# A change to a kernel

A Trainium2 kernel in raw Bass for eight cores. Each change is traced through the code before it is run; then its result is given, and at the end why.

## The inputs

From the reference program:

~~~python
kernel_name = 'mk_macaron_d1_jaxref_1024_bb3f45'
def setup_inputs(seed: int = 0):
    np.random.seed(seed)
    _w = jnp.asarray
    def _L0_attn_setup():
        import jax, jax.numpy as jnp
        import numpy as np
        B, S, E, H = (4, 4096, 1024, 16)
        D = E // H
        def _xavier(key, out_f, in_f):
            lim = float(np.sqrt(6.0 / (in_f + out_f)))
            return jax.random.uniform(key, (out_f, in_f), jnp.float32, -lim, lim)
        def _feature_map(t):
            return jax.nn.elu(t) + 1.0
        key = jax.random.key(seed)
        ks = jax.random.split(key, 9)
        x = jax.random.normal(ks[0], (B, S, E), jnp.float32)
        Wq = _xavier(ks[1], E, E)
        Wk = _xavier(ks[2], E, E)
        Wv = _xavier(ks[3], E, E)
        Wo = _xavier(ks[4], E, E)
        bq = jnp.zeros((E,), jnp.float32)
        bk = jnp.zeros((E,), jnp.float32)
        bv = jnp.zeros((E,), jnp.float32)
        bo = jnp.zeros((E,), jnp.float32)
        return {'x': x, 'Wq': Wq, 'bq': bq, 'Wk': Wk, 'bk': bk, 'Wv': Wv, 'bv': bv, 'Wo': Wo, 'bo': bo}
    _L0_attn_in = _L0_attn_setup()
    def _L0_ffn_setup():
        import jax, jax.numpy as jnp
        import numpy as np
        DIM = 1024
        MOE_HID = 512
        SHARED_HID = 2048
        N_EXPERTS = 16
        TOP_K = 2
        NORM_TOPK_PROB = True
        key = jax.random.key(seed)
        ks = jax.random.split(key, 9)
        s = 0.02
        x = jax.random.normal(ks[0], (2, 1024, DIM), dtype=jnp.float32)
        Wg = jax.random.normal(ks[1], (N_EXPERTS, DIM), dtype=jnp.float32) * s
        We_gate = jax.random.normal(ks[2], (N_EXPERTS, MOE_HID, DIM), dtype=jnp.float32) * s
        We_up = jax.random.normal(ks[3], (N_EXPERTS, MOE_HID, DIM), dtype=jnp.float32) * s
        We_down = jax.random.normal(ks[4], (N_EXPERTS, DIM, MOE_HID), dtype=jnp.float32) * s
        Ws_gate = jax.random.normal(ks[5], (SHARED_HID, DIM), dtype=jnp.float32) * s
        Ws_up = jax.random.normal(ks[6], (SHARED_HID, DIM), dtype=jnp.float32) * s
        Ws_down = jax.random.normal(ks[7], (DIM, SHARED_HID), dtype=jnp.float32) * s
        Wsg = jax.random.normal(ks[8], (1, DIM), dtype=jnp.float32) * s
        return {'x': x, 'Wg': Wg, 'We_gate': We_gate, 'We_up': We_up, 'We_down': We_down, 'Ws_gate': Ws_gate, 'Ws_up': Ws_up, 'Ws_down': Ws_down, 'Wsg': Wsg}
    _L0_ffn_in = _L0_ffn_setup()
    _d = {
        "L0_attn_x": _L0_attn_in["x"],
        "L0_attn_Wq": _L0_attn_in["Wq"],
        "L0_attn_bq": _L0_attn_in["bq"],
        "L0_attn_Wk": _L0_attn_in["Wk"],
        "L0_attn_bk": _L0_attn_in["bk"],
        "L0_attn_Wv": _L0_attn_in["Wv"],
        "L0_attn_bv": _L0_attn_in["bv"],
        "L0_attn_Wo": _L0_attn_in["Wo"],
        "L0_attn_bo": _L0_attn_in["bo"],
        "L0_ffn_Wg": _L0_ffn_in["Wg"],
        "L0_ffn_We_gate": _L0_ffn_in["We_gate"],
        "L0_ffn_We_up": _L0_ffn_in["We_up"],
        "L0_ffn_We_down": _L0_ffn_in["We_down"],
        "L0_ffn_Ws_gate": _L0_ffn_in["Ws_gate"],
        "L0_ffn_Ws_up": _L0_ffn_in["Ws_up"],
        "L0_ffn_Ws_down": _L0_ffn_in["Ws_down"],
        "L0_ffn_Wsg": _L0_ffn_in["Wsg"],
    }
    _x0 = _d["L0_attn_x"]
    _d["L0_attn_x"] = jax.random.normal(jax.random.fold_in(jax.random.key(seed), 1), (8, 2048, 1024), dtype=_x0.dtype)
    del _x0
    return _d
~~~

## The kernel

This version passes the check below. Parts that the changes do not touch are left out, as marked.

~~~python
import numpy as np
from contextlib import ExitStack
import concourse.bass as bass
import concourse.mybir as mybir
from concourse.bass_utils import run_bass_kernel_spmd
F32 = mybir.dt.float32
BF16 = mybir.dt.bfloat16
I32 = mybir.dt.int32
AF = mybir.ActivationFunctionType
ALU = mybir.AluOpType
AX = mybir.AxisListType
D = 1024
T = 2048
NTT = T // 128
NC = D // 128
NEXP = 16
HID = 512
SHID = 2048
NSTR = 3
NR = 48
PER = NR // NSTR
# ... lines 22 to 69 stand in the diff
    Wa = nc.dram_tensor("Wa", [4, 128, NC * D], F32, kind="ExternalInput")
    bq_c = nc.dram_tensor("bq_c", [128, NC], F32, kind="ExternalInput")
    b_r = nc.dram_tensor("b_r", [3, D], F32, kind="ExternalInput")
    wg_c = nc.dram_tensor("wg_c", [128, NC * 17], F32, kind="ExternalInput")
    We = [nc.dram_tensor(f"We{c}", [NEXP * 128, 4096], F32, kind="ExternalInput") for c in range(3)]
# ... lines 75 to 80 stand in the diff
        def sb(name, shape, dtype, at=None):
            n = int(np.prod(shape[1:])) * (2 if dtype == BF16 else 4)
            off = top[0] if at is None else at
            if at is None:
                top[0] = off + (n + 31) // 32 * 32
            return nc.alloc_sbuf_tensor_at(name, shape, dtype, offset=off)
        def sem(name):
            return ctx.enter_context(nc.semaphore(name))
        x_sb = sb("x_sb", [128, NTT, D], F32)
        xnT = sb("xnT", [128, NC, T], BF16)
        o_w3 = top[0]
        wst = [sb(f"wst{s}", [128, 3, 4096], BF16) for s in range(NSTR)]
        o_sl = top[0]
        slab = sb("slab", [128, 3, 2048], BF16)
        o_hts = top[0]
        hTs = sb("hTs", [128, 2, 2, 512], BF16)
        o_sg = top[0]
        sg = sb("sg", [128, 2, 512], BF16)
        o_y = top[0]
# ... lines 100 to 105 stand in the diff
        hT_r = sb("hT_r", [128, 4, 128], BF16)
        ident = sb("ident", [128, 128], BF16)
# ... lines 108 to 119 left out
        wts = sb("wts", [128, 3, NTT], F32)
# ... lines 121 to 131 left out
        den = sb("den", [128, 2, 16], F32)
        KVb = sb("KVb", [128, 8, 130], BF16)
# ... lines 134 to 142 stand in the diff
        wk = sb("wk", [128, NC, D], BF16, o_w3 + 49152)
        bk2 = sb("bk2", [2, D], BF16, o_sl)
# ... lines 145 to 166 left out
        pb = [ctx.enter_context(nc.psum_tensor(f"pb{i}", [128, 512], F32)) for i in range(8)]
        pT6 = pb[6][:, :].bitcast(BF16)
        pT7 = pb[7][:, :].bitcast(BF16)
# ... lines 170 to 173 left out
        s_w = [[sem(f"w{s}{c}_loaded") for c in range(3)] for s in range(NSTR)]
        s_sl = [sem(f"slab_loaded{c}") for c in range(3)]
# ... lines 176 to 185 stand in the diff
        p_xg = sem("rows_zeroed")
# ... lines 187 to 191 left out
        e_g = sem("gate_mm")
        e_u = sem("up_mm")
        e_h = sem("h_transposed")
        e_d = sem("down_mm")
# ... lines 196 to 222 left out
        d_h = sem("h_done")
        d_ht = sem("hT_copied")
        d_ad = sem("x_plus_shared")
        d_c0 = sem("x_plus_first")
        d_cb = sem("x_plus_second")
# ... lines 228 to 239 left out
        def lg_ap(bank, b):
            return pb[bank][:, b * 68:(b + 1) * 68]
        def lg_bank(f, b):
            return 6 if f == FFN2 and b < 2 else 7
        def sw(f, k):
            return 16 * (f * PER + k // NSTR + 1)
# ... lines 246 to 256 stand in the diff
                i = l * NTT + t
# ... lines 258 to 273 left out
            def rank(f):
# ... lines 275 to 291 left out
            def aux(f, n, j):
                for kind, a in AUX[f].get((n, j), []):
                    if kind == "ln":
                        ln_tile(LN_F1 if f == FFN1 else LN_F2, a)
                    elif kind == "lg":
                        logits(f, a)
                    elif kind == "rank":
                        rank(f)
# ... lines 300 to 307 stand in the diff
                    e.wait_ge(s_ga[slot(k)], 16 * (f * 12 + k // 4 + 1))
                    for kc in range(NC):
                        m = e.transpose(pT6[:, kc * 128:(kc + 1) * 128], xg[slot(k)][:, kc * 128:(kc + 1) * 128],
# ... lines 311 to 319 stand in the diff
                    for kc in range(4):
                        m = e.transpose(pT7[:, kc * 128:(kc + 1) * 128], h_r[:, kc * 128:(kc + 1) * 128],
# ... lines 322 to 350 stand in the diff
                                     wst[a % NSTR][:, 2, kc * 1024 + o * 512: kc * 1024 + o * 512 + 512],
                                     start=(kc == 0), stop=(kc == 3))
                    m.then_inc(e_d, 1)
# ... lines 354 to 374 stand in the diff
                            if b == 0 and hc == 0:
                                slab_in(f, a, 0)
                            e.wait_ge(a_sg, i + hc)
                            for kc in range(NC):
                                m = e.matmul(pb[0][:, :], w[:, 0, kc * 256 + hc * 128: kc * 256 + hc * 128 + 128],
                                             xcol(kc, b * 512, 512), start=(kc == 0), stop=(kc == NC - 1))
                            m.then_inc(e_g, 1)
# ... lines 382 to 387 left out
                            e.wait_ge(d_h, i + hc)
# ... lines 389 to 391 left out
                            m.then_inc(e_u, 1)
# ... lines 393 to 397 left out
                    else:
                        e.wait_ge(a_xt, f * NR + a + 1)
                        e.wait_ge(s_w[a % NSTR][0], sw(f, a))
# ... lines 401 to 405 left out
                        m.then_inc(e_g, 1)
                        h_T(f, n)
                        down_s(f, n - 1, 0, 4)
                        e.wait_ge(s_w[a % NSTR][1], sw(f, a))
                        e.wait_ge(d_h, i)
# ... lines 411 to 414 left out
                        m.then_inc(e_u, 1)
# ... lines 416 to 425 left out
            e.wait_ge(a_sg, N_G)
            e.wait_ge(d_h, N_G)
            e.wait_ge(a_y, 2 * NR)
            e.wait_ge(d_ad, 256)
            e.wait_ge(d_ht, NR)
# ... lines 431 to 540 left out
        def _(e):
# ... lines 542 to 568 left out
            def aux(f, n, j):
                for kind, a in AUX[f].get((n, j), []):
                    if kind == "ln":
                        ln_copy(LN_F1 if f == FFN1 else LN_F2, a)
            def silu(i):
                e.wait_ge(e_g, i + 1)
                if i >= 2:
# ... lines 576 to 593 stand in the diff
                        aux(f, n, 1)
# ... lines 595 to 598 left out
                        if n in LG_UNIT[f]:
                            tanh_z(f, LG_UNIT[f][n])
                        if a == 1 and b == 0:
                            tanh_d(f)
                    if f == FFN1 and kind == "S" and a == 0 and b < 2:
                        std(LN_F1, b + 2)
                        for t in range(4 * b + 8, 4 * b + 12):
                            norm(LN_F1, t)
# ... lines 607 to 614 stand in the diff
                    if f == FFN1 and kind == "S" and a == 7 and b == 3:
# ... lines 616 to 618 left out
                    if kind == "R":
                        y_copy(f, n - 1)
            for t in range(NTT):
                e.dma_start(x_sb[:, t, :], x_in[t * 128:(t + 1) * 128, :]).then_inc(s_x[t], 16)
# ... lines 623 to 635 left out
            for t in range(NTT):
                for n in range(2):
# ... lines 638 to 641 left out
                    else:
                        e.wait_ge(d_h, N_G)
                    e.activation(ek[:, n, :], pb[n][:, :], AF.Exp, bias=neg1[:, :]).then_inc(a_ek, 1)
                for n in range(2):
# ... lines 646 to 648 left out
                    e.activation(Vp[t % 2][:, 8 * n:8 * n + 8, 0:64],
                                 pb[2 + n][:, :].rearrange("p (h c) -> p h c", c=64), AF.Copy).then_inc(a_v, 1)
# ... lines 651 to 656 left out
            def q_act(i):
# ... lines 658 to 664 left out
                e.activation(eq[:, i % 2, :], pb[i % 2][:, :], AF.Exp, bias=bqs[:, qc:qc + 1]).then_inc(a_eq, 1)
                e.activation(rq[:, i % 2, :], pb[i % 2][:, :], AF.Relu, bias=bqs[:, qc:qc + 1]).then_inc(a_rq, 1)
# ... lines 667 to 689 left out
        def _(e):
            def stats(l, t):
# ... lines 692 to 694 left out
                if l == LN_AT:
                    e.wait_ge(d_cb, t + 1)
# ... lines 697 to 700 left out
                for c in range(2):
                    e.bn_stats(bst[:, t % 4, 6 * c:6 * c + 6], x_sb[:, t, c * 512:(c + 1) * 512]).then_inc(d_st, 1)
# ... lines 703 to 723 left out
            def sig(f, b):
                e.wait_ge(a_tz, f * 4 + b + 1)
                if f:
                    e.wait_ge(d_ad, 256)
                e.tensor_scalar(wts[:, 2, 4 * b:4 * b + 4], thz[:, 4 * b:4 * b + 4], 0.25, 0.25,
                                op0=ALU.mult, op1=ALU.add).then_inc(d_sig, 1)
# ... lines 730 to 750 left out
            def top_second(f):
# ... lines 752 to 763 left out
                e.tensor_tensor(M[:, :, :], oh1[:, :, :], oh2[:, :, :], op=ALU.add).then_inc(d_g, 1)
# ... lines 765 to 767 left out
            cnt, end, st = gv[:, 3, :], gv[:, 0, :], gv[:, 1, :]
# ... lines 769 to 772 left out
            def weight_rows(f):
# ... lines 774 to 779 left out
                e.tensor_scalar(cnt, cnt, BIG, None, op0=ALU.add).then_inc(d_g, 1)
                e.wait_ge(d_g, g + 15)
                e.tensor_scalar(cnt, cnt, BIG, 1.0, op0=ALU.subtract, op1=ALU.max).then_inc(d_g, 1)
# ... lines 783 to 788 left out
                e.scalar_tensor_tensor(st, cnt, -1.0, end, op0=ALU.mult, op1=ALU.add).then_inc(d_g, 1)
                e.tensor_tensor(cmp[:, :, :], bass.AP(gv, 0, [[64, 128], [0, 48], [1, 16]]),
                                bass.AP(io48, 0, [[48, 128], [1, 48], [0, 16]]), op=ALU.is_le).then_inc(d_g, 1)
# ... lines 792 to 794 left out
                e.tensor_scalar(wf, ej, 128.0, pcol[:, :], op0=ALU.mult, op1=ALU.add).then_inc(d_g, 1)
                e.tensor_tensor(m3[:, :, 1:16], e3[:, :, 1:16], e3[:, :, 0:15], op=ALU.is_equal).then_inc(d_g, 1)
                e.wait_ge(d_g, g + 23)
                e.scalar_tensor_tensor(w3[:, :, 1:16], m3[:, :, 1:16], 4096.0, w3[:, :, 1:16],
                                       op0=ALU.mult, op1=ALU.add).then_inc(d_g, 1)
                e.wait_ge(d_g, g + 24)
                if f:
                    e.wait_ge(s_w[2][2], 256)
                e.tensor_copy(wli[:, :], wf).then_inc(d_g, 1)
            def slots(f):
# ... lines 805 to 807 left out
                e.scalar_tensor_tensor(gt2[:, :, :], bass.AP(gv, 16, [[64, 128], [0, 16], [1, 16]]), 128.0, rkp,
                                       op0=ALU.mult, op1=ALU.add).then_inc(d_g, 1)
# ... lines 810 to 817 left out
            def split_slots(f):
                g = f * NGATE
                e.wait_ge(d_g, g + 30)
                e.tensor_scalar(tl, sl, 1.0 / 128, -0.49609375, op0=ALU.mult, op1=ALU.add).then_inc(d_g, 1)
                e.wait_ge(d_g, g + 31)
                e.tensor_scalar(tl, tl, BIG, None, op0=ALU.add).then_inc(d_g, 1)
# ... lines 824 to 826 left out
                e.scalar_tensor_tensor(rr, tl, -128.0, sl, op0=ALU.mult, op1=ALU.add).then_inc(d_g, 1)
                e.wait_ge(a_td, f + 1)
                if f:
                    e.wait_ge(d_cb, NTT)
                e.tensor_scalar(wts[:, 0, :], thd[:, :], 0.25, 0.25, op0=ALU.mult, op1=ALU.add).then_inc(d_g, 1)
                e.tensor_scalar(wts[:, 1, :], thd[:, :], -0.25, 0.25, op0=ALU.mult, op1=ALU.add).then_inc(d_g, 1)
            def tile_hot(f):
# ... lines 834 to 837 left out
                e.tensor_tensor(Bf[:, :, 2, :], bass.AP(io48, 0, [[48, 128], [0, 32], [1, 48]]),
                                bass.AP(gs, 32, [[96, 128], [1, 32], [0, 48]]), op=ALU.is_equal).then_inc(d_g, 1)
# ... lines 840 to 855 left out
            def indices(f):
# ... lines 857 to 860 left out
                e.tensor_copy(ixs[:, :, :].rearrange("p a j -> p (a j)"), pb[7][:, 0:144]).then_inc(d_g, 1)
# ... lines 862 to 866 left out
                e.scalar_tensor_tensor(tk, tk, -128.0, em, op0=ALU.add, op1=ALU.add).then_inc(d_g, 1)
# ... lines 868 to 872 left out
                e.scalar_tensor_tensor(em, ixs[:, 2, :], 2048.0, tk, op0=ALU.mult, op1=ALU.add).then_inc(d_g, 1)
# ... lines 874 to 917 stand in the diff
                            e.wait_ge(d_at, 8 * b + 8)
# ... lines 919 to 954 stand in the diff
                        add_shared(f, n - 1, 0, 4)
# ... lines 956 to 959 left out
                    if n in LG_UNIT[f] and not (f == FFN2 and LG_UNIT[f][n] == 2):
# ... lines 961 to 972 left out
                    if n in LG_UNIT[f]:
                        sig(f, LG_UNIT[f][n])
                    if f == FFN1 and a == 0 and b < 2:
                        for t in range(4 * b + 8, 4 * b + 12):
                            stats(LN_F1, t)
# ... lines 978 to 983 stand in the diff
                    stats(LN_F1, t)
                scales(LN_F1, b)
            ffn(FFN1)
            for t in range(NTT):
                for n in range(2):
# ... lines 989 to 992 left out
                    else:
                        e.wait_ge(e_d, N_D)
# ... lines 995 to 1009 left out
            def q_feat(i):
# ... lines 1011 to 1014 left out
                if blk < 2 and qc == 0:
                    e.wait_ge(d_cb, NTT)
                e.scalar_tensor_tensor(QT[blk % 2][:, qc, :], eq[:, i % 2, :], 1.0, rq[:, i % 2, :],
                                       op0=ALU.min, op1=ALU.add).then_inc(d_q, 1)
            for i in range(NC):
                q_feat(i)
            for t in range(NTT):
# ... lines 1022 to 1040 left out
                if t:
                    for n in range(2):
                        xs = x_sb[:, t - 1, n * 512:(n + 1) * 512]
                        e.wait_ge(e_wo, 2 * (t - 1) + n + 1)
                        e.tensor_tensor(xs, xs, pb[(5, 7)[n]][:, :], op=ALU.add).then_inc(d_at, 1)
# ... lines 1046 to 1048 left out
                if t in (10, 14):
                    logits_copy(FFN2, (t - 10) // 4)
                    sig(FFN2, (t - 10) // 4)
            for n in range(2):
                xs = x_sb[:, NTT - 1, n * 512:(n + 1) * 512]
                e.wait_ge(e_wo, 2 * (NTT - 1) + n + 1)
                e.tensor_tensor(xs, xs, pb[(5, 7)[n]][:, :], op=ALU.add).then_inc(d_at, 1)
# ... lines 1056 to 1063 stand in the diff
            r_x = e.to_reg(T - 1)
            r_y = e.to_reg(2 * T - 1)
            def shared(dst, sems, g, c):
                e.dma_start(dst[:, c, :], Ws[g * 128:(g + 1) * 128, c * 2048:(c + 1) * 2048]).then_inc(sems[c], 16)
            e.dma_start(wg[:, :, :].rearrange("p c g -> p (c g)"), wg_c[:, :]).then_inc(s_wg, 16)
            shared(slab, s_sl, 0, 0)
# ... lines 1070 to 1094 left out
            shared(slab, s_sl, 0, 2)
            e.wait_ge(s_x[13], 16)
            for c in range(3):
                shared(slab1, s_sl1, 1, c)
# ... lines 1099 to 1109 stand in the diff
                j = (k % NSTR) * PER + k // NSTR
                if k >= 4:
                    e.wait_ge(e_x, f * NR + k - 3)
                e.indirect_dma_start(
                    out=xg[slot(k)][:, :], out_offset=None, in_=xnd[:, :],
                    in_offset=bass.IndirectOffsetOnAxis(ap=gat[:, j:j + 1], axis=0),
                    bounds_check=r_x, oob_is_err=False).then_inc(s_ga[slot(k)], 16)
            def scatter(f, k):
                j = (k % NSTR) * PER + k // NSTR
                e.wait_ge(a_y, f * 2 * NR + 2 * k + 2)
                e.indirect_dma_start(
                    out=ypair[:, :], out_offset=bass.IndirectOffsetOnAxis(ap=sca[:, j:j + 1], axis=0),
                    in_=y[k % 3][:, :], in_offset=None,
                    bounds_check=r_y, oob_is_err=False).then_inc(s_sc[k % 3], 16)
            def paced(f, k, c):
                m = 3 * k + c - 3
# ... lines 1126 to 1147 stand in the diff
                        e.wait_ge(d_g, f * NGATE + G_IX)
                        for j in range(4):
                            e.memset(xg[j][:, :], 0.0).then_inc(p_xg, 1)
                        e.wait_ge(p_xg, 4 * (f + 1))
# ... lines 1152 to 1158 stand in the diff
                    if kind == "R":
                        if a + 4 < NR:
                            gather(f, a + 4)
                        if a + NSTR < NR:
                            e.wait_ge(e_g, i + 1)
                            paced(f, a + NSTR, 0)
                            weights(f, a + NSTR, 0)
# ... lines 1166 to 1178 stand in the diff
                e.wait_ge(e_d, N_D)
                e.memset(bk2[:, :], 1.0).then_inc(p_at, 1)
                for j in range(2):
                    e.memset(Vp[j][:, :, 64:65], 1.0).then_inc(p_at, 1)
                e.wait_ge(p_at, 3)
# ... lines 1184 to 1205 stand in the diff
        @block.sync
        def _(e):
# ... lines 1208 to 1211 left out
            def load_pair(f, t):
                if t == 0:
                    for j in range(3):
# ... lines 1215 to 1238 stand in the diff
def _stage(inputs):
# ... lines 1240 to 1250 left out
    We = []
    for k in ("gate", "up", "down"):
        w = arr(f"L0_ffn_We_{k}")
        We.append(c(np.concatenate([rows(w[i]) for i in range(NEXP)], 0)))
# ... lines 1255 to 1257 left out
    shared = {"Wa": Wa, "bq_c": bq, "b_r": b_r, "wg_c": wg, "We0": We[0], "We1": We[1], "We2": We[2], "Ws": Ws}
# ... lines 1259 to 1271 left out
~~~

## The check

Each version is built for the chip and then run in the instruction-level simulator with its race detector on. The run must end, and the outputs must be finite and agree with the reference within bounds. A version can fail by a data race, a semaphore race, a deadlock, NaN or inf, wrong values, a read of memory that it has not written, or a refusal by the build. The simulator fills memory that was never written with NaN and refuses most reads of bytes that still belong to an earlier tile.

## Change 1, to the kernel above

~~~diff
--- before.py
+++ after.py
@@ -22,48 +22,70 @@
 LN_EPS = 1e-5
 Z_EPS = 1e-6
 FFN1, FFN2 = 0, 1
+NYP = (6, 8)
 LN_F1, LN_AT, LN_F2 = 0, 1, 2
 SCRATCH = 4096
-def unit_order():
-    marks = "SSSS SSSS SS RRSRRSRRR SRSRRSRRSRRR SRSRRSRRSRRR SRRSRRRSRRRSRRRR SRRSRRRSRRRSRRRRR SSSS".replace(" ", "")
-    u = []
-    for m in marks:
-        if m == "S":
-            i = sum(v[0] == "S" for v in u)
-            u.append(("S", i // 4, i % 4))
-        else:
-            u.append(("R", sum(v[0] == "R" for v in u), 0))
-    return u
-UNITS = unit_order()
-NU = len(UNITS)
-N_G = sum(2 if u[0] == "S" else 1 for u in UNITS)
-N_D = sum(8 if u[0] == "S" else 2 for u in UNITS)
-G0, D0, S0 = [], [], []
-R_UNIT, S_UNIT = {}, {}
-CONS = []
-for _n, _u in enumerate(UNITS):
-    G0.append((G0[-1] + (2 if UNITS[_n - 1][0] == "S" else 1)) if _n else 0)
-    D0.append((D0[-1] + (8 if UNITS[_n - 1][0] == "S" else 2)) if _n else 0)
-    S0.append((S0[-1] + (1 if UNITS[_n - 1][0] == "S" else 0)) if _n else 0)
-    if _u[0] == "S":
-        S_UNIT[_u[1], _u[2]] = _n
-        CONS += [("add", S0[_n] * 8 + o + 1) for o in range(8)]
-    else:
-        R_UNIT[_u[1]] = _n
-        CONS += [("y", _u[1] * 2 + o + 1) for o in range(2)]
+class Plan:
+    def __init__(self, lead, tail):
+        self.units = []
+        for m in lead.replace(" ", ""):
+            if m == "S":
+                i = sum(u[0] == "S" for u in self.units)
+                self.units.append(("S", i // 4, i % 4))
+            else:
+                self.units.append(("R", sum(u[0] == "R" for u in self.units), 0))
+        self.units += [("S", g, b) for g, b in tail]
+        self.S = {(u[1], u[2]): n for n, u in enumerate(self.units) if u[0] == "S"}
+        self.R = {u[1]: n for n, u in enumerate(self.units) if u[0] == "R"}
+        self.first = {self.S[7, b]: self.S[6, b] for b in range(4)} if len(tail) == 8 else {}
+        self.G0, self.D0, self.A0, self.hslot, self.cons = [], [], [], [], []
+        g = d = a = i = 0
+        for n, u in enumerate(self.units):
+            self.G0.append(g)
+            self.D0.append(d)
+            self.A0.append(a)
+            self.hslot.append(i % 2)
+            g += 2 if u[0] == "S" else 1
+            i += u[0] == "S"
+            if u[0] == "R":
+                self.cons += [("y", u[1] * 2 + o + 1) for o in range(2)]
+                d += 2
+            elif n not in self.first.values():
+                self.cons += [("add", a + o + 1) for o in range(8)]
+                d += 8
+                a += 8
+        if len(tail) == 8:
+            for n, u in enumerate(self.units):
+                if u[0] == "S" and u[1] >= 6:
+                    self.hslot[n] = {(6, 0): 0, (6, 1): 1, (7, 0): 2, (7, 1): 3,
+                                     (6, 2): 0, (7, 2): 2, (6, 3): 1, (7, 3): 3}[u[1], u[2]]
+        self.n_g, self.n_d = g, d
+P = [Plan("SSSS SSSS SS RRSRRSRRR SRSRRSRRSRRR SRSRRSRRSRRR SRRSRRRSRRRSRRRR SRRSRRRSRRRSRRRRR",
+          [(7, 0), (7, 1), (7, 2), (7, 3)]),
+     Plan("SSSS SSSS SS RRS RRRS RRRS RRRS RRRS RRRS RRRS RRRS RRRS RRRS RRRS RRRS RRRRS RRRRS RRRRR",
+          [(6, 0), (6, 1), (7, 0), (7, 1), (6, 2), (7, 2), (6, 3), (7, 3)])]
+NU = len(P[0].units)
+N_G = P[0].n_g
+N_D = P[0].n_d
+COMBINE = [
+    {(P[0].S[7, 2], 2): [0], (P[0].S[7, 2], 4): [1], (P[0].S[7, 3], 2): [2], (P[0].S[7, 3], 4): [3]},
+    {(P[1].S[7, 0], 4): [0], (P[1].S[7, 1], 2): [1], (P[1].S[7, 1], 4): [2, 3], (P[1].S[6, 2], 2): [4],
+     (P[1].S[6, 2], 4): [5, 6], (P[1].S[7, 2], 4): [7, 8], (P[1].S[6, 3], 2): [9], (P[1].S[6, 3], 4): [10, 11],
+     (P[1].S[7, 3], 4): [12, 13]},
+]
 AUX = {
-    FFN1: {(S_UNIT[0, b], 0): [("lg", b)] for b in range(4)},
-    FFN2: {(S_UNIT[0, 0], 0): [("ln", 10)], (S_UNIT[0, 0], 1): [("ln", 11)], (S_UNIT[0, 0], 2): [("lg", 2)],
-           **{(S_UNIT[0, 1], j): [("ln", 12 + j)] for j in range(4)},
-           (S_UNIT[0, 2], 0): [("lg", 3)]},
+    FFN1: {(P[0].S[0, b], 0): [("lg", b)] for b in range(4)},
+    FFN2: {(P[1].S[0, 0], 0): [("ln", 10)], (P[1].S[0, 0], 1): [("ln", 11)], (P[1].S[0, 0], 2): [("lg", 2)],
+           **{(P[1].S[0, 1], j): [("ln", 12 + j)] for j in range(4)},
+           (P[1].S[0, 2], 0): [("lg", 3)]},
 }
 for _b in range(3):
     for _j in range(4):
-        AUX[FFN1].setdefault((S_UNIT[0, _b], _j), []).append(("ln", 4 * _b + 4 + _j))
+        AUX[FFN1].setdefault((P[0].S[0, _b], _j), []).append(("ln", 4 * _b + 4 + _j))
 for _f in (FFN1, FFN2):
-    AUX[_f][S_UNIT[1, 0], 3] = [("rank", 0)]
-    AUX[_f][S_UNIT[1, 3], 1] = [("idx", 0)]
-LG_UNIT = {FFN1: {S_UNIT[0, b]: b for b in range(4)}, FFN2: {S_UNIT[0, 0]: 2, S_UNIT[0, 2]: 3}}
+    AUX[_f][P[_f].S[1, 0], 3] = [("rank", 0)]
+    AUX[_f][P[_f].S[1, 3], 1] = [("idx", 0)]
+LG_UNIT = {FFN1: {P[0].S[0, b]: b for b in range(4)}, FFN2: {P[1].S[0, 0]: 2, P[1].S[0, 2]: 3}}
 def build():
     nc = bass.Bass("TRN2", target_bir_lowering=False, dynamic_dma_scratch_size=SCRATCH)
     x_in = nc.dram_tensor("x_in", [T, D], F32, kind="ExternalInput")
@@ -75,6 +97,7 @@
     Ws = nc.dram_tensor("Ws", [8 * 128, 6144], F32, kind="ExternalInput")
     out = nc.dram_tensor("out", [T, D], F32, kind="ExternalOutput")
     xnd = nc.dram_tensor("xnd", [T, D], BF16)
+    Wb = [nc.dram_tensor(f"Wb{c}", [NEXP * 128, 4096], BF16) for c in range(3)]
     ypair = nc.dram_tensor("ypair", [2 * T, D], F32)
     with ExitStack() as ctx:
         top = [(nc.sbuf_base + 31) // 32 * 32]
@@ -100,6 +123,7 @@
         y = [sb(f"y{j}", [128, D], F32) for j in range(3)]
         o_xg = top[0]
         xg = [sb(f"xg{j}", [128, D], BF16) for j in range(4)]
+        o_xt = top[0]
         xgT = sb("xgT", [128, 2, NC, 128], BF16)
         o_h = top[0]
         h_r = sb("h_r", [128, 512], BF16)
@@ -134,9 +158,11 @@
         L17 = sb("L17", [128, NTT, 17], F32)
         o_w2 = o_w3 + 2 * 24576
         slab1 = sb("slab1", [128, 3, 2048], BF16, o_w2)
+        hTx = sb("hTx", [128, 2, 2, 512], BF16, o_xt)
         xn = [sb(f"xn{j}", [128, D], BF16, o_y + 2048 * j) for j in range(4)]
         yp = [sb(f"yp{j}", [128, 2, D], F32, at) for j, at in enumerate(
-            (o_xg, o_w2 + 16384, o_w3, o_w3 + 8192, o_w3 + 16384, o_w3 + 24576))]
+            (o_xg, o_w2 + 16384, o_w3, o_w3 + 8192, o_w3 + 16384, o_w3 + 24576,
+             o_w3 + 32768, o_w3 + 40960))]
         wo = sb("wo", [128, NC, D], BF16, o_w3)
         wq = sb("wq", [128, NC, D], BF16, o_w3 + 16384)
         wv = sb("wv", [128, NC, D], BF16, o_w3 + 32768)
@@ -176,10 +202,11 @@
         s_sl1 = [sem(f"slab1_loaded{c}") for c in range(3)]
         s_ga = [sem(f"rows_gathered{j}") for j in range(4)]
         s_sc = [sem(f"y_scattered{j}") for j in range(3)]
-        s_yp = [sem(f"ypair_loaded{j}") for j in range(6)]
+        s_yp = [sem(f"ypair_loaded{j}") for j in range(8)]
         s_wa = [sem(f"attn_w_loaded{j}") for j in range(4)]
         s_bk = [sem("k_bias_loaded"), sem("v_bias_loaded")]
         s_bo = sem("o_bias_loaded")
+        s_ct = [sem(f"w_cast{c}") for c in range(3)]
         s_out = [sem(f"out_stored{j}") for j in range(2)]
         p_set = sem("pool_consts")
         p_at = sem("attn_rows_set")
@@ -246,11 +273,14 @@
         def sl_count(f, g):
             return 16 * (f * 7 + (1 if g == 0 else g))
         def yp_count(f, t):
-            return f * (3 if t % 6 < 4 else 2) + t // 6 + 1
+            return t // 6 + 1 if f == FFN1 else (0 if t % 8 > 5 else 3 if t % 8 < 4 else 2) + t // 8 + 1
         def slot(j):
             return j % 4
-        def bc(ap_t, fs, off, dims):
-            return bass.AP(ap_t, off, [[fs, 128]] + dims)
+        def slab_of(f, g):
+            return slab1 if g == 1 or (f == FFN2 and g == 7) else slab
+        def hid(f, n, hc):
+            j = P[f].hslot[n]
+            return hTs[:, j, hc, :] if j < 2 else hTx[:, j - 2, hc, :]
         @block.tensor
         def _(e):
             def ln_tile(l, t):
@@ -300,8 +330,8 @@
                     else:
                         invert(f)
             def rows_T(f, n):
-                if n + 1 < NU and UNITS[n + 1][0] == "R":
-                    k = UNITS[n + 1][1]
+                if n + 1 < NU and P[f].units[n + 1][0] == "R":
+                    k = P[f].units[n + 1][1]
                     if k == 0:
                         e.wait_ge(a_ln, (NTT if f == FFN1 else 3 * NTT))
                     e.wait_ge(a_xt, f * NR + k)
@@ -311,9 +341,9 @@
                                         ident[:, :])
                     m.then_inc(e_x, 1)
             def h_T(f, n):
-                if n and UNITS[n - 1][0] == "R":
-                    k = UNITS[n - 1][1]
-                    e.wait_ge(d_h, f * N_G + G0[n - 1] + 1)
+                if n and P[f].units[n - 1][0] == "R":
+                    k = P[f].units[n - 1][1]
+                    e.wait_ge(d_h, f * N_G + P[f].G0[n - 1] + 1)
                     e.wait_ge(d_ht, f * NR + k)
                     if k == 0:
                         e.wait_ge(d_g, f * NGATE + 44)
@@ -322,29 +352,32 @@
                                         ident[:, :])
                     m.then_inc(e_h, 1)
             def down_s(f, n, o0, o1):
-                if n < 0 or UNITS[n][0] != "S":
+                if n < 0 or P[f].units[n][0] != "S" or n in P[f].first.values():
                     return
-                w = slab1 if UNITS[n][1] == 1 else slab
-                sp = S0[n] % 2
-                e.wait_ge(d_h, f * N_G + G0[n] + 2)
-                if UNITS[n][2] == 0:
-                    slab_in(f, UNITS[n][1], 2)
+                parts = [P[f].first[n], n] if n in P[f].first else [n]
+                e.wait_ge(d_h, f * N_G + P[f].G0[n] + 2)
+                for p in parts:
+                    if P[f].units[p][2] == 0:
+                        slab_in(f, P[f].units[p][1], 2)
                 for o in range(o0, o1):
-                    q = D0[n] + o
+                    q = P[f].D0[n] + o
                     drained(f, q)
-                    for hc in range(2):
-                        m = e.matmul(pb[2 + q % 4][:, :], hTs[:, sp, hc, (o // 2) * 128:(o // 2) * 128 + 128],
-                                     w[:, 2, hc * 1024 + (o % 2) * 512: hc * 1024 + (o % 2) * 512 + 512],
-                                     start=(hc == 0), stop=(hc == 1))
+                    for i, p in enumerate(parts):
+                        w = slab_of(f, P[f].units[p][1])
+                        for hc in range(2):
+                            m = e.matmul(pb[2 + q % 4][:, :],
+                                         hid(f, p, hc)[:, (o // 2) * 128:(o // 2) * 128 + 128],
+                                         w[:, 2, hc * 1024 + (o % 2) * 512: hc * 1024 + (o % 2) * 512 + 512],
+                                         start=(i + hc == 0), stop=(p == n and hc == 1))
                     m.then_inc(e_d, 1)
             def down_r(f, n):
-                if n < 0 or UNITS[n][0] != "R":
+                if n < 0 or P[f].units[n][0] != "R":
                     return
-                a = UNITS[n][1]
+                a = P[f].units[n][1]
                 e.wait_ge(d_ht, f * NR + a + 1)
                 e.wait_ge(s_w[a % NSTR][2], sw(f, a))
                 for o in range(2):
-                    q = D0[n] + o
+                    q = P[f].D0[n] + o
                     drained(f, q)
                     for kc in range(4):
                         m = e.matmul(pb[2 + q % 4][:, :], hT_r[:, kc, :],
@@ -354,21 +387,23 @@
             def slab_in(f, g, c):
                 if g == 1:
                     e.wait_ge(s_sl1[c], 16 * (f + 1))
+                elif f == FFN2 and g == 7:
+                    e.wait_ge(s_sl1[c], 48)
                 else:
                     e.wait_ge(s_sl[c], sl_count(f, g))
             def drained(f, q):
                 if q >= 4:
-                    who, cnt = CONS[q - 4]
+                    who, cnt = P[f].cons[q - 4]
                     if who == "add":
                         e.wait_ge(d_ad, f * 256 + cnt)
                     else:
                         e.wait_ge(a_y, f * 2 * NR + cnt)
             def ffn(f):
                 l = LN_F1 if f == FFN1 else LN_F2
-                for n, (kind, a, b) in enumerate(UNITS):
-                    i = f * N_G + G0[n]
+                for n, (kind, a, b) in enumerate(P[f].units):
+                    i = f * N_G + P[f].G0[n]
                     if kind == "S":
-                        w = slab1 if a == 1 else slab
+                        w = slab_of(f, a)
                         if a == 0:
                             e.wait_ge(a_ln, l * NTT + 4 * b + 4)
                         for hc in range(2):
@@ -576,18 +611,18 @@
                     e.wait_ge(d_h, i - 1)
                 e.activation(sg[:, i % 2, :], pb[0][:, :], AF.Silu).then_inc(a_sg, 1)
             def y_copy(f, n):
-                if n >= 0 and UNITS[n][0] == "R":
-                    k = UNITS[n][1]
+                if n >= 0 and P[f].units[n][0] == "R":
+                    k = P[f].units[n][1]
                     if k >= 3:
                         e.wait_ge(s_sc[k % 3], 16 * (f * 16 + k // 3))
                     for o in range(2):
-                        q = D0[n] + o
+                        q = P[f].D0[n] + o
                         e.wait_ge(e_d, f * N_D + q + 1)
                         e.activation(y[k % 3][:, o * 512:(o + 1) * 512], pb[2 + q % 4][:, :],
                                      AF.Copy).then_inc(a_y, 1)
             def ffn(f):
-                for n, (kind, a, b) in enumerate(UNITS):
-                    i = f * N_G + G0[n]
+                for n, (kind, a, b) in enumerate(P[f].units):
+                    i = f * N_G + P[f].G0[n]
                     silu(i)
                     aux(f, n, 0)
                     if kind == "S":
@@ -607,8 +642,8 @@
                     if f == FFN2 and kind == "S" and a == 0 and b == 0:
                         for t in range(12, 16):
                             norm(LN_F2, t)
-                    if n + 1 < NU and UNITS[n + 1][0] == "R":
-                        k = UNITS[n + 1][1]
+                    if n + 1 < NU and P[f].units[n + 1][0] == "R":
+                        k = P[f].units[n + 1][1]
                         e.wait_ge(e_x, f * NR + k + 1)
                         e.activation(xgT[:, k % 2, :, :].rearrange("p c t -> p (c t)"), pT6,
                                      AF.Copy).then_inc(a_xt, 1)
@@ -874,44 +909,47 @@
                 e.wait_ge(d_g, g + 49)
                 e.tensor_copy(sca[:, :], em).then_inc(d_g, 1)
             def gate_point(f, n, p):
-                if n == S_UNIT[0, 3] and p == 4:
+                if n == P[f].S[0, 3] and p == 4:
                     top_first(f)
-                if n == S_UNIT[1, 0] and p == 1:
+                if n == P[f].S[1, 0] and p == 1:
                     top_second(f)
-                if n == S_UNIT[1, 1]:
+                if n == P[f].S[1, 1]:
                     if p == 0:
                         weight_rows(f)
                     if p == 2:
                         slots(f)
                     if p == 4:
                         split_slots(f)
-                if n == S_UNIT[1, 2]:
+                if n == P[f].S[1, 2]:
                     if p == 0:
                         tile_hot(f)
                     if p == 1:
                         tile_fields(f)
                     if p >= 2:
                         row_hot(f, p - 2)
-                if n == S_UNIT[1, 3]:
+                if n == P[f].S[1, 3]:
                     if p == 0:
                         row_hot(f, 3)
                     if p == 3:
                         indices(f)
+            added = [{}, {}]
+            mixed = [0, 0]
             def tail_point(f, n, p):
-                if n in (S_UNIT[7, 2], S_UNIT[7, 3]) and p in (2, 4):
-                    t = 2 * (n - S_UNIT[7, 2]) + p // 2 - 1
+                for t in COMBINE[f].get((n, p), []):
                     combine(f, t)
                     if f == FFN1:
                         stats(LN_AT, t)
                     if f == FFN1 and t == 3:
                         scales(LN_AT, 0)
             def add_shared(f, n, o0, o1):
-                if n < 0 or UNITS[n][0] != "S":
+                if n < 0 or P[f].units[n][0] != "S" or n in P[f].first.values():
                     return
-                kind, a, b = UNITS[n]
+                kind, a, b = P[f].units[n]
                 if o0 == 0:
                     if a:
-                        e.wait_ge(d_ad, f * 256 + 8 * S0[S_UNIT[a - 1, b]] + 8)
+                        e.wait_ge(d_ad, added[f][b])
+                        if mixed[f]:
+                            e.wait_ge(d_cb, mixed[f])
                     else:
                         e.wait_ge(d_sig, f * 4 + b + 1)
                         if f:
@@ -919,36 +957,38 @@
                             e.wait_ge(a_xn, 2 * NTT + 4 * b + 4)
                         else:
                             e.wait_ge(a_xn, 4 * b + 4)
+                    added[f][b] = f * 256 + P[f].A0[n] + 8
                 for o in range(o0, o1):
                     t = 4 * b + o // 2
-                    q = D0[n] + o
+                    q = P[f].D0[n] + o
                     xs = x_sb[:, t, (o % 2) * 512:(o % 2) * 512 + 512]
                     e.wait_ge(e_d, f * N_D + q + 1)
                     e.scalar_tensor_tensor(xs, pb[2 + q % 4][:, :], wts[:, 2, t:t + 1], xs,
                                            op0=ALU.mult, op1=ALU.add).then_inc(d_ad, 1)
             def combine(f, t):
                 i = f * NTT + t
-                e.wait_ge(s_yp[t % 6], 32 * yp_count(f, t))
-                e.wait_ge(d_ad, f * 256 + 8 * S0[S_UNIT[7, t // 4]] + 8)
+                e.wait_ge(s_yp[t % NYP[f]], 32 * yp_count(f, t))
+                e.wait_ge(d_ad, added[f][t // 4])
                 e.wait_ge(d_g, f * NGATE + G_W)
-                e.scalar_tensor_tensor(x_sb[:, t, :], yp[t % 6][:, 0, :], wts[:, 0, t:t + 1], x_sb[:, t, :],
+                e.scalar_tensor_tensor(x_sb[:, t, :], yp[t % NYP[f]][:, 0, :], wts[:, 0, t:t + 1], x_sb[:, t, :],
                                        op0=ALU.mult, op1=ALU.add).then_inc(d_c0, 1)
                 e.wait_ge(d_c0, i + 1)
-                e.scalar_tensor_tensor(x_sb[:, t, :], yp[t % 6][:, 1, :], wts[:, 1, t:t + 1], x_sb[:, t, :],
+                e.scalar_tensor_tensor(x_sb[:, t, :], yp[t % NYP[f]][:, 1, :], wts[:, 1, t:t + 1], x_sb[:, t, :],
                                        op0=ALU.mult, op1=ALU.add).then_inc(d_cb, 1)
+                mixed[f] = i + 1
             def hT_copy(f, n):
-                if n >= 0 and UNITS[n][0] == "R":
-                    k = UNITS[n][1]
+                if n >= 0 and P[f].units[n][0] == "R":
+                    k = P[f].units[n][1]
                     e.wait_ge(e_h, f * NR + k + 1)
                     e.tensor_copy(hT_r[:, :, :].rearrange("p c t -> p (c t)"), pT7[:, 0:512]).then_inc(d_ht, 1)
             def hidden(f, n, hc):
-                i = f * N_G + G0[n]
+                i = f * N_G + P[f].G0[n]
                 e.wait_ge(a_sg, i + hc + 1)
                 e.wait_ge(e_u, i + hc + 1)
-                dst = hTs[:, S0[n] % 2, hc, :] if UNITS[n][0] == "S" else h_r[:, :]
+                dst = hid(f, n, hc) if P[f].units[n][0] == "S" else h_r[:, :]
                 e.tensor_tensor(dst, sg[:, (i + hc) % 2, :], pb[1][:, :], op=ALU.mult).then_inc(d_h, 1)
             def ffn(f):
-                for n, (kind, a, b) in enumerate(UNITS):
+                for n, (kind, a, b) in enumerate(P[f].units):
                     hT_copy(f, n - 1)
                     gate_point(f, n, 0)
                     if kind == "R":
@@ -978,6 +1018,9 @@
                         scales(LN_F1, b + 2)
                     gate_point(f, n, 4)
                     tail_point(f, n, 4)
+                if f == FFN2:
+                    combine(f, 14)
+                    combine(f, 15)
                 add_shared(f, NU - 1, 0, 8)
             for b in range(2):
                 for t in range(4 * b, 4 * b + 4):
@@ -1056,8 +1099,6 @@
             stats(LN_F2, NTT - 1)
             scales(LN_F2, 3)
             ffn(FFN2)
-            for t in range(4, 16):
-                combine(FFN2, t)
         @block.gpsimd
         def _(e):
             r_w = e.to_reg(NEXP * 128 - 1)
@@ -1099,11 +1140,17 @@
             e.wait_ge(s_sl1[0], 16)
             for c in range(3):
                 e.dma_start(wst[0][:, c, :], We[c][0:128, :]).then_inc(s_w[0][c], 16)
+            def cast(i0, i1):
+                for i in range(i0, i1):
+                    if i >= 9:
+                        e.wait_ge(s_ct[i % 3], 16 * (i // 3))
+                    e.dma_start(Wb[i % 3][i // 3 * 128:i // 3 * 128 + 128, :],
+                                We[i % 3][i // 3 * 128:i // 3 * 128 + 128, :]).then_inc(s_ct[i % 3], 16)
             def weights(f, k, c):
                 s, i = k % NSTR, k // NSTR
                 j = s * PER + i
                 e.indirect_dma_start(
-                    out=wst[s][:, c, :], out_offset=None, in_=We[c][:, :],
+                    out=wst[s][:, c, :], out_offset=None, in_=(We, Wb)[f][c][:, :],
                     in_offset=bass.IndirectOffsetOnAxis(ap=wli[:, j:j + 1], axis=0),
                     bounds_check=r_w, oob_is_err=False).then_inc(s_w[s][c], 16)
             def gather(f, k):
@@ -1126,22 +1173,27 @@
                 if m >= 0:
                     e.wait_ge(s_w[(m // 3) % NSTR][m % 3], sw(f, m // 3))
             def next_shared(f, n, c):
-                if n < 0 or UNITS[n][0] != "S" or UNITS[n][2] != 3 or UNITS[n][1] in (1, 7):
+                if n < 0 or P[f].units[n][0] != "S" or P[f].units[n][2] != 3 or P[f].units[n][1] in ((1, 7), (1, 6, 7))[f]:
                     return
-                g = UNITS[n][1]
+                g = P[f].units[n][1]
                 if c == 2:
-                    e.wait_ge(e_d, f * N_D + D0[n] + 8)
+                    e.wait_ge(e_d, f * N_D + P[f].D0[n] + 8)
                 else:
-                    e.wait_ge((e_g, e_u)[c], f * N_G + G0[n] + 2)
+                    e.wait_ge((e_g, e_u)[c], f * N_G + P[f].G0[n] + 2)
                 shared(slab, s_sl, 2 if g == 0 else g + 1, c)
             def ffn(f):
-                for n, (kind, a, b) in enumerate(UNITS):
-                    i = f * N_G + G0[n]
+                for n, (kind, a, b) in enumerate(P[f].units):
+                    i = f * N_G + P[f].G0[n]
                     next_shared(f, n, 0)
                     next_shared(f, n, 1)
                     next_shared(f, n - 1, 2)
+                    if kind == "S" and a == 1 and b == 0:
+                        cast(*((3, 6), (45, 48))[f])
                     if kind == "S" and a == 1 and b == 1:
                         e.wait_ge(d_g, f * NGATE + G_WL)
+                        if f == FFN2:
+                            for c in range(3):
+                                e.wait_ge(s_ct[c], 16 * NEXP)
                         for c in range(3):
                             weights(f, 1, c)
                     if kind == "S" and a == 1 and b == 3:
@@ -1152,7 +1204,7 @@
                         for k in range(4):
                             gather(f, k)
                     if kind == "S" and a == 2 and b == 0:
-                        e.wait_ge(e_d, f * N_D + D0[S_UNIT[1, 3]] + 8)
+                        e.wait_ge(e_d, f * N_D + P[f].D0[P[f].S[1, 3]] + 8)
                         for c in range(3):
                             paced(f, 2, c)
                             weights(f, 2, c)
@@ -1166,13 +1218,16 @@
                             e.wait_ge(e_u, i + 1)
                             paced(f, a + NSTR, 1)
                             weights(f, a + NSTR, 1)
-                    if n and UNITS[n - 1][0] == "R":
-                        k = UNITS[n - 1][1]
-                        e.wait_ge(e_d, f * N_D + D0[n - 1] + 2)
+                    if n and P[f].units[n - 1][0] == "R":
+                        k = P[f].units[n - 1][1]
+                        e.wait_ge(e_d, f * N_D + P[f].D0[n - 1] + 2)
                         if k + NSTR < NR:
                             paced(f, k + NSTR, 2)
                             weights(f, k + NSTR, 2)
                         scatter(f, k)
+                        if f == FFN2 and k == NR - 1:
+                            for c in range(3):
+                                shared(slab1, s_sl1, 7, c)
             def attn_w(dst, j):
                 e.dma_start(dst[:, :, :].rearrange("p c o -> p (c o)"), Wa[j, :, :]).then_inc(s_wa[j], 16)
             def attn_rows():
@@ -1184,22 +1239,28 @@
                 e.dma_start(bk2[0:1, :], b_r[0:1, :]).then_inc(s_bk[0], 16)
                 e.dma_start(bvr[:, :], b_r[1:2, :]).then_inc(s_bk[1], 16)
                 e.dma_start(bor[:, :], b_r[2:3, :]).then_inc(s_bo, 16)
+            cast(0, 3)
             ffn(FFN1)
             e.wait_ge(s_yp[3], 32 * yp_count(FFN1, 3))
             attn_w(wk, 0)
             attn_w(wv, 1)
             attn_rows()
+            cast(6, 16)
             e.wait_ge(d_cb, NTT)
             attn_w(wq, 2)
             attn_w(wo, 3)
+            cast(16, 28)
             e.wait_ge(e_kv, NTT)
             for c in range(3):
                 shared(slab, s_sl, 0, c)
             for c in range(3):
                 shared(slab1, s_sl1, 1, c)
+            cast(28, 42)
             e.wait_ge(e_wo, 2 * NTT)
             for c in range(3):
-                e.dma_start(wst[0][:, c, :], We[c][0:128, :]).then_inc(s_w[0][c], 16)
+                e.wait_ge(s_ct[c], 16)
+                e.dma_start(wst[0][:, c, :], Wb[c][0:128, :]).then_inc(s_w[0][c], 16)
+            cast(42, 45)
             ffn(FFN2)
             for j in range(3):
                 e.wait_ge(s_sc[j], 16 * 32)
@@ -1215,24 +1276,29 @@
                         e.wait_ge(s_sc[j], 256 * (f + 1))
                 if f == FFN1 and t == 4:
                     e.wait_ge(s_wa[1], 16)
-                if t >= 6:
-                    e.wait_ge(d_cb, f * NTT + t - 5)
+                if t >= NYP[f]:
+                    e.wait_ge(d_cb, f * NTT + t - NYP[f] + 1)
                 for k in range(2):
-                    e.dma_start(yp[t % 6][:, k, :], ypair[k * T + t * 128:k * T + (t + 1) * 128, :]
-                                ).then_inc(s_yp[t % 6], 16)
+                    e.dma_start(yp[t % NYP[f]][:, k, :], ypair[k * T + t * 128:k * T + (t + 1) * 128, :]
+                                ).then_inc(s_yp[t % NYP[f]], 16)
             for t in range(NTT):
                 store_xn(LN_F1, t)
             for t in range(NTT):
                 load_pair(FFN1, t)
             for t in range(NTT):
                 store_xn(LN_F2, t)
-            for t in range(6):
+            def store_out(b):
+                for t in range(4 * b, 4 * b + 4):
+                    e.wait_ge(d_cb, NTT + t + 1)
+                    e.wait_ge(d_ad, 256 + P[FFN2].A0[P[FFN2].S[7, b]] + 2 * (t % 4) + 2)
+                    e.dma_start(out[t * 128:(t + 1) * 128, :], x_sb[:, t, :]).then_inc(s_out[t % 2], 16)
+            for t in range(12):
                 load_pair(FFN2, t)
-            for t in range(NTT):
-                e.wait_ge(d_cb, NTT + t + 1)
-                e.dma_start(out[t * 128:(t + 1) * 128, :], x_sb[:, t, :]).then_inc(s_out[t % 2], 16)
-                if t + 6 < NTT:
-                    load_pair(FFN2, t + 6)
+            store_out(0)
+            for t in range(12, 16):
+                load_pair(FFN2, t)
+            for b in range(1, 4):
+                store_out(b)
             for j in range(2):
                 e.wait_ge(s_out[j], 16 * 8)
     return nc
~~~

### Trace

1. Hunks in order.
- Plan tables: `UNITS` becomes `P[f]`. FFN2 gets its own order and tail, `first`, `hslot`, `cons`; `COMBINE` and `NYP` are new.
- DRAM: `Wb` bf16 [2048, 4096] x3.
- SBUF: `hTx` over `xgT`; `yp` grows from 6 to 8.
- Semaphores: two more `s_yp`, three `s_ct`. Helpers: `yp_count`, `slab_of`, `hid`; `bc` is dropped.
- TensorE: `down_s` sums two units in banks 2 to 5; `slab_in` has a 48 case.
- ScalarE: renames.
- VectorE: `added`, `mixed`, `COMBINE`, tiles 14 and 15 before the last add; the loop after `ffn(FFN2)` goes.
- GpSimd: `cast`, weights from `Wb` in FFN2, `slab1` reloaded with group 7 after the last R.
- Sync: pair loads modulo `NYP`, `store_out`.

2. Do the orders hold 80 units? FFN2 lead: S = 10 + 1 + 11 + 2 = 24, R = 2 + 33 + 8 + 5 = 48; the tail adds 8 S. FFN1 lead: 28 S and 48 R, tail 4. Both have 80 units and 112 gate counts. Down counts are 352 and 320. `N_D` and `N_G` serve as bases after FFN1, so 352 and 112 are right. `cons` grows exactly where `d` grows, so `drained` finds the consumer of q-4.

3. Does `hTx` fit, and is `xgT` dead? Both are 2*8*128*2 = 4096 and 2*2*512*2 = 4096 bytes. The first write is `hidden` of (7,0), after `e.wait_ge(e_u, i + hc + 1)`. TensorE matmuls complete in program order (the Trainium skill, TensorE: Matmul & The Clock Gate), so R47's reads of `xgT` are finished. That closes.

4. Are hidden slots reused early? Tail slots are 0,1,2,3,0,2,1,3. If the down of unit n-1 runs within unit n, (7,0) reads slots 0 and 2 during (7,1), before (6,2) rewrites 0 and (7,2) rewrites 2. (7,1) reads 1 and 3 during (6,2), before (6,3) and (7,3). (7,2) reads 0 and 2 in (6,3). The exact S-branch placement on TensorE is left out, but each slot has at least the two-unit distance of the old alternation.

5. PSUM sum: `start=(i + hc == 0)`, `stop=(p == n and hc == 1)`. Four matmuls into one bank, started once, with no other group in that bank between them. Correct.

6. `slab1` for group 7: issued after `e_d` reaches D0 of R47 plus 2. Slot 47 % 3 = 2, so `wst[2]` is fully read; 12288 bytes stop below `yp[1]` at +16384. Counts for `s_sl1` are 16, 32, 48, matching `slab_in`. `next_shared` skips 6 and 7 in FFN2, and slab 6 has count 16*13. All agree.

7. Casts: ranges 0-3, 3-6, 6-16, 16-28, 28-42, 42-45, 45-48 cover 48, or 16 per array. From i = 9 each waits for all earlier casts of that array, so the wait for 16 is already determined. FFN2 gathers wait `16 * NEXP` = 256. The fp32 to bf16 cast is issued from GpSimd, which the Trainium skill (DMA: Bandwidth & Descriptors) requires. `Wb[c][0:128]` waits `s_ct[c]` 16. Closed.

8. Pair buffers: FFN1 slots 0-3 load three times, 4-5 twice, 6-7 never; `yp_count` for FFN2 adds 3, 2, 0. t = 8: 3 + 1 + 1 = 5, right. `yp[6]` and `yp[7]` take o_w3 + 32768 to 49152, the end of `wst[1]`, after the scatter waits. Reuse at t = 8 waits `d_cb` 16 + 1, tile 0's combine. `COMBINE` ascends 0 to 13, then 14 and 15, so counts name the right tile. Sync: load 11 needs tile 3, `store_out(0)` needs (7,0)'s adds, load 12 needs tile 4; no later combine is needed earlier.

9. Order between combine and shared add: both update `x_sb` in place. Tile 0 is combined at (7,0) point 4, where `added[1][0]` is still (5,0)'s count. Then (7,0)'s add waits `d_cb` for `mixed`. The sum does not depend on this order. `store_out` waits for both counts. No race here.

10. What about a combine placed in the unit that performs the adds? `COMBINE` has `(P[1].S[7, 1], 2): [1]`. In unit n = (7,1), VectorE calls `add_shared(f, n - 1, ...)` for (7,0). The R branch prints `add_shared(f, n - 1, 0, 4)`, so adds are issued in pieces; the S branch lies in left-out lines. On the first piece, with `o0 == 0`, `added[f][b] = f * 256 + P[f].A0[n] + 8` is recorded: the count of all eight adds.
Take numbers: A0 of (7,0) is 24 * 8 = 192, so `added[1][0]` = 456. After a first half of four adds, `d_ad` can reach only 452. Then `combine(1)` emits `e.wait_ge(d_ad, added[f][t // 4])`, a wait for 456, on the VectorE queue. The increments 453 to 456 come from adds later on that same queue. VectorE is strict FIFO, so they never issue.

11. Does point 2 fall between the pieces? Five points 0 to 4 surround an S unit; `gate_point` and `tail_point` 4 print at its end. With two hidden halves and two add halves, the middle point comes after the first add half and first hidden half, before the second add half. The left-out lines would have to place all eight adds, or none, before point 2 to avoid it. None before it would make `added` stay 256 + A0 of (5,0) + 8; that is possible only if the first piece follows point 2.
The earlier code never exercised this: its combines at (7,2) and (7,3) concerned tiles 0 to 3, whose adds for (7,0) finished in unit (7,1). The new table meets it three times: tile 1 at (7,1), tile 4 at (6,2) and tile 9 at (6,3), each with n-1 the unit adding that very block.

12. Remaining places: tiles 2 and 3 at point 4 have the adds issued by the end of the unit. Tiles 8 and 12, 13 rely on (5,2) and (5,3), since (6,2) and (6,3) add nothing. Tiles 14 and 15 precede the last `add_shared`, which waits `d_cb` 32. None adds a fault.

13. Weighing: buffers, counts, casts and slots agree. The weak place is `added` taking the eight-add total at the first piece, while the point-2 combine of the same block waits for it on the same in-order engine. If the left-out S branch splits the adds around point 2, as the five-point layout suggests, the forecast is that VectorE stops at tile 1's combine in FFN2 on every schedule, and TensorE and Sync stop behind it. The unseen placement leaves a pass possible.

Verdict before the run: it deadlocks (chance of passing: 42 in 100).

### Result

The version deadlocked.

~~~text
DeadlockException: Deadlock detected!
simulate(): machine quiescent with 5 timeline(s) still parked — deadlock:
  Core 0: DVE waits for an instruction of its own.
  Core 0: DVE is stuck at I-16586 (EventSemaphore, just before kernel.py:973): x_plus_shared (Sem205) is 452 and must be >= 456. DVE I-16592 (TensorScalarPtr, kernel.py:966) would add 1, but comes 6 instructions after this wait, on the same engine; 27 more instructions would add to it.
  Core 0: PL is stuck at I-18438 (EventSemaphore): barrier_Pool_Activation_PE_DVE_SP_gather (Sem96) is 0 and must be >= 4. ACT I-18429 (Drain, just after kernel.py:612) would add 1, but comes 22 instructions after I-13595, where ACT is stuck; 3 more instructions would add to it.
  Core 0: SP is stuck at I-18353 (EventSemaphore, just before kernel.py:1282): x_plus_second (Sem207) is 17 and must be >= 18. DVE I-16590 (TensorScalarPtr, kernel.py:976) would add 1, but comes 4 instructions after I-16586, where DVE is stuck; 14 more instructions would add to it.
  Core 0: PE is stuck at I-11298 (EventSemaphore, just before kernel.py:368): h_done (Sem203) is 215 and must be >= 216. DVE I-16597 (TensorTensor, kernel.py:989) would add 1, but comes 11 instructions after I-16586, where DVE is stuck; 8 more instructions would add to it.
  Core 0: ACT is stuck at I-13595 (EventSemaphore, just before kernel.py:612): gate_mm (Sem172) is 217 and must be >= 218. PE I-11337 (Matmult, kernel.py:414) would add 1, but comes 39 instructions after I-11298, where PE is stuck; 6 more instructions would add to it.
~~~

## Why change 1 failed

Another version passed the same check. Against the failing version:

~~~diff
--- before.py
+++ after.py
@@ -957,7 +957,6 @@
                             e.wait_ge(a_xn, 2 * NTT + 4 * b + 4)
                         else:
                             e.wait_ge(a_xn, 4 * b + 4)
-                    added[f][b] = f * 256 + P[f].A0[n] + 8
                 for o in range(o0, o1):
                     t = 4 * b + o // 2
                     q = P[f].D0[n] + o
@@ -965,6 +964,7 @@
                     e.wait_ge(e_d, f * N_D + q + 1)
                     e.scalar_tensor_tensor(xs, pb[2 + q % 4][:, :], wts[:, 2, t:t + 1], xs,
                                            op0=ALU.mult, op1=ALU.add).then_inc(d_ad, 1)
+                added[f][b] = f * 256 + P[f].A0[n] + o1
             def combine(f, t):
                 i = f * NTT + t
                 e.wait_ge(s_yp[t % NYP[f]], 32 * yp_count(f, t))
~~~

The message parks DVE at a wait for `d_ad` (`x_plus_shared`) of 456 with 452 reached. `d_cb` stands at 17, so tile 0 is combined and this is `combine(1)`, placed by `(P[1].S[7, 1], 2): [1]`. `add_shared` for (7,0) runs in pieces inside unit (7,1). On the first piece `added[f][b] = f * 256 + P[f].A0[n] + 8` already records 256 + 192 + 8 = 456, while only four adds stand ahead of the combine: 452. `e.wait_ge(d_ad, added[f][t // 4])` therefore waits for adds that follow it on the same queue; the message puts the next one 6 instructions later. PE, ACT, SP and PL stop behind DVE.

The deciding rule is the order of the code on one queue; a skill page calls the VectorE queue strict FIFO, and the message agrees.

The repair records `+ o1` after each piece, so the wait asks for 452, which covers `o` 0 to 3, tiles 0 and 1. Tiles 4 and 9 likewise lie in the first four adds of their blocks. This is a cure. In the passing kernel combines in (7,2) and (7,3) took tiles 0 to 3, whose adds were all issued in (7,1). A chip would hang too, by that queue order (not run).

The trace in hindsight. Step 10 decided it, with the exact 456 and 452. One detail of step 11 is false, without effect on the forecast: the adds do not come in two halves. The message puts the next add 6 and the second hidden half 11 instructions after the wait, which leaves room for only two adds between them, so there are at least three pieces. Step 11 rested on left-out lines: the placing of point 2 between add pieces was inferred. The message settles it: four adds are done, and `h_done` 215 = 112 + 102 + 1 shows that one hidden half of (7,1) ran before the wait. Step 4 also leaned on unseen S-branch lines; the passing run in the simulator bears on it. Tiles 4 and 9, named in step 11 as further stops, were not reached; the passing version removes them as well.

To carry over. When a combine is moved into the unit whose shared adds are issued in pieces on the same engine, compare the count that it waits for with the adds already issued ahead of it on that queue.
